# A change to a kernel

A Trainium2 kernel in Tile for eight cores. Each change is traced through the code before it is run; then its result is given, and at the end why.

## The inputs

From the reference program:

~~~python
kernel_name = 'mk_seq_preln_d1_jaxref_r4_5ad24f'
_drawn_inputs = setup_float32
def setup_float32(seed: int=0):
    np.random.seed(seed)
    _w = jnp.asarray
    def _L0_attn_setup():
        import jax, jax.numpy as jnp
        import numpy as np
        EMB = 256
        HEADS = 16
        key = jax.random.key(0)
        ks = jax.random.split(key, 6)
        s = 1.0 / np.sqrt(EMB)
        x = jax.random.normal(ks[0], (2, 512, EMB), dtype=jnp.float32)
        Wk = jax.random.normal(ks[1], (EMB, EMB), dtype=jnp.float32) * s
        Wq = jax.random.normal(ks[2], (EMB, EMB), dtype=jnp.float32) * s
        Wv = jax.random.normal(ks[3], (EMB, EMB), dtype=jnp.float32) * s
        Wo = jax.random.normal(ks[4], (EMB, EMB), dtype=jnp.float32) * s
        bo = jax.random.normal(ks[5], (EMB,), dtype=jnp.float32) * s
        return {'x': x, 'Wk': Wk, 'Wq': Wq, 'Wv': Wv, 'Wo': Wo, 'bo': bo}
    _L0_attn_in = _L0_attn_setup()
    def _L0_ffn_setup():
        import jax, jax.numpy as jnp
        import numpy as np
        B, T, D = (4, 512, 256)
        H, DH, E, SEL = (8, 64, 5, 2)
        def _topk_mask(logits, k):
            _, idx = jax.lax.top_k(logits, k)
            return jnp.sum(jax.nn.one_hot(idx, logits.shape[-1], dtype=logits.dtype), axis=-2)
        key = jax.random.key(0)
        ks = jax.random.split(key, 7)
        s = 0.02
        x = jax.random.normal(ks[0], (B, T, D), dtype=jnp.float32)
        Wq = jax.random.normal(ks[1], (D, H * DH), dtype=jnp.float32) * s
        Wk = jax.random.normal(ks[2], (D, H * DH), dtype=jnp.float32) * s
        Ws = jax.random.normal(ks[3], (D, H * E), dtype=jnp.float32) * s
        Wd = jax.random.normal(ks[4], (D, H * E), dtype=jnp.float32) * s
        Wv = jax.random.normal(ks[5], (E, D, DH), dtype=jnp.float32) * s
        Wo = jax.random.normal(ks[6], (E, DH, D), dtype=jnp.float32) * s
        return {'x': x, 'Wq': Wq, 'Wk': Wk, 'Ws': Ws, 'Wd': Wd, 'Wv': Wv, 'Wo': Wo}
    _L0_ffn_in = _L0_ffn_setup()
    _d = {'L0_attn_x': _L0_attn_in['x'], 'L0_attn_Wk': _L0_attn_in['Wk'], 'L0_attn_Wq': _L0_attn_in['Wq'], 'L0_attn_Wv': _L0_attn_in['Wv'], 'L0_attn_Wo': _L0_attn_in['Wo'], 'L0_attn_bo': _L0_attn_in['bo'], 'L0_ffn_Wq': _L0_ffn_in['Wq'], 'L0_ffn_Wk': _L0_ffn_in['Wk'], 'L0_ffn_Ws': _L0_ffn_in['Ws'], 'L0_ffn_Wd': _L0_ffn_in['Wd'], 'L0_ffn_Wv': _L0_ffn_in['Wv'], 'L0_ffn_Wo': _L0_ffn_in['Wo']}
    _x0 = _d['L0_attn_x']
    _d['L0_attn_x'] = jax.random.normal(jax.random.fold_in(jax.random.key(0), 1), (32, 512, 256), dtype=_x0.dtype)
    del _x0
    return _d
def setup_float32(seed=0):
    import zlib
    import numpy as np
    out = dict(_drawn_inputs(seed))
    spreads = {}
    factors = {'L0_attn_Wk': 2.908,
     'L0_attn_Wq': 2.859,
     'L0_ffn_Wq': 8.0,
     'L0_ffn_Wk': 8.0,
     'L0_ffn_Ws': 6.204,
     'L0_ffn_Wd': 5.668,
     'L0_ffn_Wv': 2.857,
     'L0_ffn_Wo': 2.765}
    for name, (base, spread) in spreads.items():
        noise = np.random.default_rng([zlib.crc32(name.encode()), seed]).standard_normal(out[name].shape)
        drawn = base * np.exp(spread * noise) if base else spread * noise
        out[name] = jnp.asarray(drawn.astype(out[name].dtype))
    for name, factor in factors.items():
        out[name] = (out[name] * factor).astype(out[name].dtype)
    return out
def setup_inputs():
    return {k: jnp.asarray(v).astype(jnp.bfloat16) for k, v in setup_float32(0).items()}
~~~

## The kernel

This version passes the check below.

~~~python
import concourse.tile as tile
import concourse.bass as bass
from concourse import mybir
from concourse.masks import make_identity
dt = mybir.dt
A = mybir.AluOpType
F = mybir.ActivationFunctionType
AX = mybir.AxisListType
BF = dt.bfloat16
FP = dt.float32
HF = dt.float16
NB = 4
LO, HI = 1e-30, 1e30
def input_shard_spec():
    return {}
def kernel(tc, ins, outs):
    nc = tc.nc
    x = ins["L0_attn_x"]
    out = outs[0]
    eps_ln = 1e-5
    from contextlib import ExitStack
    with ExitStack() as es:
        cst = es.enter_context(tc.sbuf_pool(name="cst", bufs=1))
        b2 = es.enter_context(tc.sbuf_pool(name="b2", bufs=2))
        b3 = es.enter_context(tc.sbuf_pool(name="b3", bufs=3))
        x4 = es.enter_context(tc.sbuf_pool(name="x4", bufs=3))
        pp = es.enter_context(tc.sbuf_pool(name="pp", bufs=6))
        psS = es.enter_context(tc.psum_pool(name="psS", bufs=3))
        psM = es.enter_context(tc.psum_pool(name="psM", bufs=2))
        pid = nc.sync.partition_id()
        xt = [cst.tile([128, 4, 256], BF, name=f"x{b}") for b in range(NB)]
        for b in range(1):
            nc.sync.dma_start(out=xt[b][:], in_=x[bass.ds(pid * NB + b, 1)].rearrange("o (p t) d -> p (o t) d", t=4))
        ident = cst.tile([128, 128], BF, name="ident")
        make_identity(nc, ident[:])
        identh = cst.tile([128, 128], HF, name="identh")
        wnat = {}
        natall = b3.tile([128, 2624], HF, name="PR")[:, 0:2048].bitcast(BF).rearrange("p (w c i) -> p w c i", w=4, c=2)
        for i, n in enumerate(["Wk", "Wq", "Wv", "Wo"]):
            wnat[n] = natall[:, i]
            eng = nc.scalar if i % 2 == 0 else nc.sync
            eng.dma_start(out=wnat[n], in_=ins["L0_attn_" + n][:].rearrange("(c p) i -> p c i", p=128))
        for b in range(1, NB):
            nc.sync.dma_start(out=xt[b][:], in_=x[bass.ds(pid * NB + b, 1)].rearrange("o (p t) d -> p (o t) d", t=4))
        bo = cst.tile([128, 256], BF, name="bo")
        nc.sync.dma_start(out=bo[:], in_=ins["L0_attn_bo"][:].unsqueeze(0).broadcast_to([128, 256]))
        wq2 = cst.tile([128, 2, 512], BF, name="wq2")
        nc.sync.dma_start(out=wq2[:], in_=ins["L0_ffn_Wq"][:].rearrange("(c p) n -> p c n", p=128))
        wk2 = cst.tile([128, 2, 512], BF, name="wk2")
        nc.sync.dma_start(out=wk2[:], in_=ins["L0_ffn_Wk"][:].rearrange("(c p) n -> p c n", p=128))
        wvg = cst.tile([128, 2, 400], BF, name="wvg")
        for c in range(2):
            nc.sync.dma_start(out=wvg[:, c, 0:320].rearrange("p (e k) -> p e k", e=5),
                              in_=ins["L0_ffn_Wv"][:, 128 * c:128 * c + 128, :].rearrange("e p k -> p e k"))
        nc.sync.dma_start(out=wvg[:, :, 320:360], in_=ins["L0_ffn_Ws"][:].rearrange("(c p) n -> p c n", p=128))
        nc.sync.dma_start(out=wvg[:, :, 360:400], in_=ins["L0_ffn_Wd"][:].rearrange("(c p) n -> p c n", p=128))
        wo2 = cst.tile([128, 3, 256], BF, name="wo2")
        nc.gpsimd.memset(wo2[:, 2, :], 0.0)
        wo2f = ins["L0_ffn_Wo"][:].rearrange("e k d -> (e k) d")
        nc.sync.dma_start(out=wo2[:, 0:2, :], in_=wo2f[0:256, :].rearrange("(c p) d -> p c d", p=128))
        nc.sync.dma_start(out=wo2[0:64, 2, :], in_=wo2f[256:320, :])
        mhalf = cst.tile([128, 4], FP, name="mhalf")
        nc.gpsimd.memset(mhalf[:], -0.5)
        V1 = [cst.tile([128, 4, 336], HF, name=f"V1_{i}") for i in range(2)]
        V2 = [cst.tile([128, 4, 8, 66], HF, name=f"V2_{i}") for i in range(3)]
        for i in range(2):
            nc.gpsimd.memset(V1[i][:, :, 0:288].rearrange("p t (h d) -> p t h d", d=18)[:, :, :, 16:18], 1.0)
            nc.gpsimd.memset(V1[i][:, :, 288:336], 1.0)
        for i in range(3):
            nc.gpsimd.memset(V2[i][:, :, :, 64:66], 1.0)
        G = cst.tile([128, 2 * NB], FP, name="G")
        ones1 = cst.tile([128, 1], BF, name="ones1")
        nc.gpsimd.memset(ones1[:], 1.0)
        SS = [cst.tile([128, 1344], HF, name=f"SS{i}") for i in range(2)]
        for i in range(2):
            nc.gpsimd.memset(SS[i][:, 1280:1344], 0.0)
        R1 = cst.tile([128, NB + 1, 64], FP, name="R1")
        R2 = cst.tile([128, NB + 1, 32], FP, name="R2")
        wT = {}
        pmask = cst.tile([128, 2], FP, name="pmask")
        st = [dict() for _ in range(NB)]
        from contextlib import nullcontext
        hp = nullcontext
        queue = {"D": [], "P": []}
        order = [0]
        def later(eng, chain, cost, fn, deadline=1000, ready=0):
            order[0] += 1
            queue[eng].append((deadline, order[0], chain, ready, cost, fn))
            queue[eng].sort(key=lambda q: q[:2])
        def pop(eng, now):
            seen = set()
            for q in queue[eng]:
                if q[2] not in seen and q[3] <= now:
                    queue[eng].remove(q)
                    q[5]()
                    return q[4]
                seen.add(q[2])
            return 0
        def pending(chain):
            return any(q[2] == chain for e in "DP" for q in queue[e])
        def flush(chain):
            while pending(chain):
                for e in "DP":
                    for q in [q for q in queue[e] if q[2] == chain]:
                        queue[e].remove(q)
                        q[5]()
        def ln_stats(src, n):
            bs = b3.tile([128, n, 6], FP, name=f"bs{n}")
            mv = b3.tile([128, n, 2], FP, name=f"mv{n}")
            for t in range(n):
                nc.vector.bn_stats(bs[:, t, :], src[t])
            for t in range(n):
                nc.vector.bn_aggr(mv[:, t, :], bs[:, t, :])
            ve = b3.tile([128, n], FP, name=f"ve{n}")
            nc.vector.tensor_scalar(ve[:], mv[:, :, 1], eps_ln, None, A.add)
            rs = b3.tile([128, n], FP, name=f"rs{n}")
            nc.gpsimd.tensor_tensor(rs[:], ve[:], mhalf[:, 0:n], A.pow)
            credit["P"] -= 0.25 * n
            return mv, rs
        def ln_apply(src, n, mv, rs, eng):
            xn = b2.tile([128, n, 256], HF, name=f"xn{n}")
            for t in range(n):
                eng.tensor_scalar(xn[:, t, :], src[t], mv[:, t, 0:1], rs[:, t:t + 1], A.subtract, A.mult)
            if eng is nc.gpsimd:
                credit["P"] -= 0.53 * n
            return xn
        credit = {"E": 0.0, "D": 0.0, "P": 0.0}
        def transpose_all(src, n, name):
            tp = psM.tile([128, 2, 128 * n], HF, name="m")
            for k in range(2):
                for t in range(n):
                    nc.tensor.transpose(tp[:, k, 128 * t:128 * t + 128], src[t][:, 128 * k:128 * k + 128], identh[:])
            d = b2.tile([128, 2, 128 * n], HF, name=name)
            with hp():
                nc.vector.tensor_copy(d[:], tp[:])
            return d
        def prep_first():
            def evac(eng, dst, src):
                if eng is nc.scalar:
                    nc.scalar.activation(dst, src, F.Copy)
                else:
                    eng.tensor_copy(dst, src)
            def wtrans(n, eng):
                tp = psM.tile([128, 2, 256], BF, name="m")
                for c in range(2):
                    for k in range(2):
                        nc.tensor.transpose(tp[:, k, 128 * c:128 * c + 128], wnat[n][:, c, 128 * k:128 * k + 128], ident[:])
                t = cst.tile([128, 2, 256], BF, name=f"wT{n}")
                evac(eng, t[:], tp[:])
                wT[n] = t
            src = [xt[0][:, t, :] for t in range(4)]
            bs = b3.tile([128, 4, 6], FP, name="bs4")
            mv = b3.tile([128, 4, 2], FP, name="mv4")
            for t in range(4):
                nc.vector.bn_stats(bs[:, t, :], src[t])
            for t in range(4):
                nc.vector.bn_aggr(mv[:, t, :], bs[:, t, :])
            ve = b3.tile([128, 4], FP, name="ve4")
            nc.vector.tensor_scalar(ve[:], mv[:, :, 1], eps_ln, None, A.add)
            rs = b3.tile([128, 4], FP, name="rs4")
            nc.gpsimd.tensor_tensor(rs[:], ve[:], mhalf[:], A.pow)
            wtrans("Wk", nc.scalar)
            wtrans("Wq", nc.scalar)
            nc.vector.tensor_copy(identh[:], ident[:])
            for par in range(2):
                nc.vector.tensor_reduce(pmask[:, par:par + 1], ident[:].rearrange("p (s two d) -> p s two d", two=2, d=16)[:, :, par, :], AX.XY, A.add)
            wtrans("Wv", nc.scalar)
            wtrans("Wo", nc.scalar)
            nm = b3.tile([128, 4], FP, name="nm4")
            nc.vector.scalar_tensor_tensor(nm[:], mv[:, :, 0], -1.0, rs[:], A.mult, A.mult)
            xn = b2.tile([128, 4, 256], HF, name="xn4")
            for t in range(4):
                nc.vector.tensor_scalar(xn[:, t, :], src[t], rs[:, t:t + 1], nm[:, t:t + 1], A.mult, A.add)
            tp = [psS.tile([128, 512], HF, name="S") for _ in range(2)]
            for t in range(4):
                for k in range(2):
                    nc.tensor.transpose(tp[k][:, 128 * t:128 * t + 128], xn[:, t, 128 * k:128 * k + 128], identh[:])
            xT = b2.tile([128, 2, 512], HF, name="xT1")
            evac(nc.vector, xT[:, 0, :], tp[0][:])
            evac(nc.scalar, xT[:, 1, :], tp[1][:])
            qT = b2.tile([128, 2, 512], HF, name="q1T")
            kT = b2.tile([128, 2, 2, 512], HF, name="k1T")
            for c in range(2):
                kd = b2.tile([128, 512], HF, name="kd")
                for w, dst, eng in (("Wk", kd[:], nc.vector), ("Wq", qT[:, c, :], nc.scalar)):
                    ps = psM.tile([128, 512], FP, name="m")
                    for k in range(2):
                        nc.tensor.matmul(ps[:], wT[w][:, k, 128 * c:128 * c + 128], xT[:, k, :], start=(k == 0), stop=(k == 1))
                    evac(eng, dst, ps[:])
                for par in range(2):
                    nc.vector.tensor_scalar(kT[:, c, par, :], kd[:], pmask[:, par:par + 1], None, A.mult)
            st[0].update(q1=qT, k1=kT)
            return xT
        def prep_first_v(xT):
            for tp in range(2):
                ps = psM.tile([128, 2, 256], FP, name="m")
                for j in range(2):
                    t = 2 * tp + j
                    for k in range(2):
                        nc.tensor.matmul(ps[:, j, :], xT[:, k, 128 * t:128 * t + 128], wT["Wv"][:, k, :], start=(k == 0), stop=(k == 1))
                with hp():
                    nc.vector.tensor_copy(V1[0][:, 2 * tp:2 * tp + 2, 0:288].rearrange("p t (h d) -> p t h d", d=18)[:, :, :, 0:16], ps[:].rearrange("p t (h d) -> p t h d", d=16))
                yield 0.55, 0.6, 0
        def check(R, slot):
            n = R.free_size()
            t = b2.tile([128, 64], FP, name="chk")
            nc.vector.tensor_scalar(t[:, 0:n], R, LO, None, A.is_ge)
            nc.vector.scalar_tensor_tensor(t[:, 0:n], R, HI, t[:, 0:n], A.is_le, A.mult)
            nc.vector.tensor_reduce(G[:, slot:slot + 1], t[:, 0:n], AX.X, A.min)
        def proj(w, xT, j, dst):
            ps = psM.tile([128, 512], FP, name="m")
            for k in range(2):
                nc.tensor.matmul(ps[:], w[:, k, 128 * j:128 * j + 128], xT[:, k, :], start=(k == 0), stop=(k == 1))
            with hp():
                nc.vector.tensor_copy(dst, ps[:])
        def prep1(b):
            src = [xt[b][:, t, :] for t in range(4)]
            mv, rs = ln_stats(src, 4)
            xn = ln_apply(src, 4, mv, rs, nc.gpsimd)
            yield 0, 1.8, 5
            xT = transpose_all([xn[:, t, :] for t in range(4)], 4, "xT1")
            yield 0.6, 0.65, 1
            qT = b2.tile([128, 2, 512], HF, name="q1T")
            kT = b2.tile([128, 2, 2, 512], HF, name="k1T")
            for c in range(2):
                kd = b2.tile([128, 512], HF, name="kd")
                proj(wT["Wk"], xT, c, kd[:])
                for par in range(2):
                    later("P", ("k", b), 1.05, lambda c=c, par=par, kd=kd: nc.gpsimd.tensor_scalar(kT[:, c, par, :], kd[:], pmask[:, par:par + 1], None, A.mult), need[("p", b)])
                yield 0.55, 0.6, 0
                proj(wT["Wq"], xT, c, qT[:, c, :])
                yield 0.55, 0.6, 0
                ps = psM.tile([128, 2, 256], FP, name="m")
                for j in range(2):
                    t = 2 * c + j
                    for k in range(2):
                        nc.tensor.matmul(ps[:, j, :], xT[:, k, 128 * t:128 * t + 128], wT["Wv"][:, k, :], start=(k == 0), stop=(k == 1))
                with hp():
                    nc.vector.tensor_copy(V1[b % 2][:, 2 * c:2 * c + 2, 0:288].rearrange("p t (h d) -> p t h d", d=18)[:, :, :, 0:16], ps[:].rearrange("p t (h d) -> p t h d", d=16))
                yield 0.55, 0.6, 0
            st[b].update(q1=qT, k1=kT)
        def resid(b):
            st[b]["x2"] = x4.tile([128, 4, 256], FP, name="x2")
            for hf in range(2):
                later("P", ("r", b), 1.1, lambda hf=hf: nc.gpsimd.tensor_tensor(st[b]["x2"][:, 2 * hf:2 * hf + 2, :], xt[b][:, 2 * hf:2 * hf + 2, :], bo[:].unsqueeze(1).broadcast_to([128, 2, 256]), A.add), 0)
        def mid(b, hf):
            O1 = st[b]["O1"]
            ts = (2 * hf, 2 * hf + 1)
            if hf == 0:
                resid(b)
                st[b]["mo"] = b3.tile([128, 4, 40, 2], HF, name="mo")
            x2, mo = st[b]["x2"], st[b]["mo"]
            credit["P"] -= pop("P", now[0]) if hf == 0 else 0
            oT = transpose_all([O1[:, t, :] for t in ts], 2, "oT")
            yield 0.3, 0.35, 1
            flush(("r", b))
            ps = psM.tile([128, 2, 256], FP, name="m")
            for j in range(2):
                for k in range(2):
                    nc.tensor.matmul(ps[:, j, :], oT[:, k, 128 * j:128 * j + 128], wT["Wo"][:, k, :], start=(k == 0), stop=(k == 1))
            with hp():
                nc.vector.tensor_tensor(x2[:, ts[0]:ts[1] + 1, :], ps[:], x2[:, ts[0]:ts[1] + 1, :], A.add)
            yield 0.8, 0.6, 0
            src = [x2[:, t, :] for t in ts]
            mv, rs = ln_stats(src, 2)
            yield 0, 1.0, 2
            xn = ln_apply(src, 2, mv, rs, nc.vector)
            yield 0, 0.6, 1
            xT = transpose_all([xn[:, j, :] for j in range(2)], 2, "xT2")
            yield 0.3, 0.35, 1
            xv = b2.tile([128, 2, 320], HF, name="xv")
            gl = b2.tile([128, 2, 16, 5], FP, name="gl")
            for j in range(2):
                ps = psM.tile([128, 400], FP, name="m")
                for k in range(2):
                    nc.tensor.matmul(ps[:], xT[:, k, 128 * j:128 * j + 128], wvg[:, k, :], start=(k == 0), stop=(k == 1))
                with hp():
                    nc.vector.tensor_copy(gl[:, j, :, :], ps[:, 320:400].rearrange("p (g e) -> p g e", e=5))
                    nc.vector.tensor_scalar(xv[:, j, :], ps[:, 0:320], 0.5, None, A.mult)
                yield 0.45, 0.55, 0
            yield 0, 0, 1
            glf = gl[:].rearrange("p t g e -> p (t g) e")
            th = b2.tile([128, 2, 40], FP, name="th")
            nc.scalar.activation(th[:], gl[:, :, 0:8, :], F.Tanh, scale=0.5)
            m1 = b2.tile([128, 32], FP, name="m1")
            eq = b2.tile([128, 32, 5], FP, name="eq")
            m1b = m1[:].unsqueeze(2).broadcast_to([128, 32, 5])
            msk = b2.tile([128, 2, 80], HF, name="msk")
            wv = b2.tile([128, 2, 40, 2], HF, name="wv")
            ch, dl = ("v", b, hf), need[("m", b, hf)]
            def top_a():
                nc.vector.tensor_reduce(m1[:], glf, AX.X, A.max)
                nc.vector.tensor_tensor(eq[:], glf, m1b, A.is_equal)
            def top_b():
                nc.vector.scalar_tensor_tensor(eq[:], eq[:], -1e30, glf, A.mult, A.add)
                nc.vector.tensor_reduce(m1[:], eq[:], AX.X, A.max)
            def top_c():
                nc.vector.tensor_tensor(msk[:].rearrange("p t (g e) -> p (t g) e", e=5), glf, m1b, A.is_ge)
                for j in range(2):
                    nc.vector.scalar_tensor_tensor(wv[:, j, :, :], th[:, j, :].unsqueeze(2).broadcast_to([128, 40, 2]), 1.0,
                                                   msk[:, j, 0:40].unsqueeze(2).broadcast_to([128, 40, 2]), A.add, A.mult)
            later("D", ch, 0.5, top_a, dl)
            later("D", ch, 0.5, top_b, dl)
            later("D", ch, 0.55, top_c, dl)
            if hf == 0:
                st[b]["qk2"] = b3.tile([128, 4, 2, 512], HF, name="qk2")
            qk2 = st[b]["qk2"]
            def vtile(j):
                t = {}
                def alloc():
                    t["pr"] = b3.tile([128, 2624], HF, name="PR")[:, 0:2560].rearrange("p (h e k) -> p h e k", h=8, e=5)
                def adds():
                    pr = t["pr"]
                    e, sp = ("D", 0.45) if (b, ts[j]) == (3, 3) else ("P", 1.1)
                    eng = nc.vector if e == "D" else nc.gpsimd
                    s1 = b2.tile([128, 8, 2, 64], HF, name="s1")
                    s2 = b2.tile([128, 8, 64], HF, name="s2")
                    for hh in range(2):
                        later(e, ch, sp, lambda hh=hh: eng.tensor_tensor(s1[:, 4 * hh:4 * hh + 4], pr[:, 4 * hh:4 * hh + 4, 0:2, :], pr[:, 4 * hh:4 * hh + 4, 2:4, :], A.add), dl)
                    later(e, ch, sp, lambda: eng.tensor_tensor(s2[:], s1[:, :, 0, :], s1[:, :, 1, :], A.add), dl)
                    later(e, ch, sp, lambda: eng.tensor_tensor(V2[b % 3][:, ts[j], :, 0:64], s2[:], pr[:, :, 4, :], A.add), dl)
                moe_prod(lambda: t["pr"], lambda: xv[:, j, :].rearrange("p (e k) -> p e k", e=5).unsqueeze(1).broadcast_to([128, 8, 5, 64]), lambda: wv[:, j, :, :],
                         ch, dl, alloc, adds)
            vtile(0)
            vtile(1)
            later("D", ch, 0.16, lambda: nc.vector.tensor_copy(mo[:, ts[0]:ts[1] + 1], msk[:, :, 40:80].unsqueeze(3).broadcast_to([128, 2, 40, 2])), dl)
            for p in range(4):
                ps = psM.tile([128, 2, 256], FP, name="m")
                for i, w in enumerate((wq2, wk2)):
                    for k in range(2):
                        nc.tensor.matmul(ps[:, i, :], w[:, k, 128 * p:128 * p + 128], xT[:, k, :], start=(k == 0), stop=(k == 1))
                nc.vector.tensor_copy(qk2[:, p, :, 256 * hf:256 * hf + 256], ps[:])
                yield 0.55, 0.6, 0
        def moe_prod(pr, a, w, chain, deadline, before, after):
            def piece(h0, h1):
                if h0 == 0:
                    before()
                nc.vector.tensor_tensor(pr()[:, h0:h1].rearrange("p h e (a b) -> p h e a b", b=2),
                                        a()[:, h0:h1].rearrange("p h e (a b) -> p h e a b", b=2),
                                        w()[:, 5 * h0:5 * h1].rearrange("p (h e) b -> p h e b", e=5).unsqueeze(3).broadcast_to([128, h1 - h0, 5, 32, 2]), A.mult)
                if h1 == 8:
                    after()
            for h0, h1, c in ((0, 3, 0.57), (3, 6, 0.57), (6, 8, 0.4)):
                later("D", chain, c, lambda h0=h0, h1=h1: piece(h0, h1), deadline)
        def fin(b, cc, half, mode):
            O2, mo, x2, y = st[b]["O2"], st[b]["mo"], st[b]["x2"], st[b]["y"]
            src, t_ = {}, {}
            ch = ("f", b, half)
            dl = now[0] + 16
            flush(("v", b, half))
            def prod(t):
                def alloc():
                    pr = src[t] = t_[t] = b3.tile([128, 2624], HF, name="PR")
                    if mode == "pe":
                        nc.vector.memset(pr[:, 2560:2624], 0.0)
                def after():
                    if mode != "pe":
                        pr = src[t]
                        ss = SS[t % 2]
                        src[t] = ss
                        for hh in range(2):
                            later(*(("P", ch, 1.3) if mode == "pool" else ("D", ch, 0.4)), lambda hh=hh: (nc.gpsimd if mode == "pool" else nc.vector).tensor_tensor(ss[:, 640 * hh:640 * hh + 640], pr[:, 640 * hh:640 * hh + 640], pr[:, 1280 + 640 * hh:1280 + 640 * hh + 640], A.add), dl)
                moe_prod(lambda: t_[t][:, 0:2560].rearrange("p (h e k) -> p h e k", h=8, e=5), lambda: O2[:, t, :, :].unsqueeze(2).broadcast_to([128, 8, 5, 64]),
                         lambda: mo[:, t, :, :], ch, dl, alloc, after)
            nh = 8 if mode == "pe" else 4
            t0, t1 = 2 * half, 2 * half + 1
            prod(t0)
            prod(t1)
            yield "wait", ch, 2 if mode == "pool" else 0
            uts = {}
            for t in (t0, t1):
                tp = psM.tile([128, 3, 128], FP, name="m")
                for k in range(3):
                    for h in range(nh):
                        nc.tensor.matmul(tp[:, k, :], src[t][:, 320 * h + 128 * k:320 * h + 128 * k + 128], identh[:], start=(h == 0), stop=(h == nh - 1))
                uT = uts[t] = b2.tile([128, 3, 128], HF, name="uT")
                if b >= 3:
                    nc.scalar.activation(uT[:], tp[:], F.Copy)
                else:
                    nc.vector.tensor_copy(uT[:], tp[:])
                yield 0.07 * 3 * nh, 0.5, 1
            if b != SAFE:
                yield "next"
            ps = psM.tile([128, 2, 256], FP, name="m")
            for t in (t0, t1):
                for k in range(3):
                    nc.tensor.matmul(ps[:, t - t0, :], uts[t][:, k, :], wo2[:, k, :], start=(k == 0), stop=(k == 2))
            if (b, half) == (3, 1):
                nc.vector.tensor_reduce(yl[:, 512:513], G[:], AX.X, A.min)
                nc.vector.tensor_copy(yl[:, 513:514], yl[:, 512:513])
                ydst, pay = yl[:, 0:512].rearrange("p (t d) -> p t d", t=2), yl[:]
            else:
                ydst = y[:, t0:t1 + 1, :]
                pay = ydst.rearrange("p t d -> p (t d)")
            nc.vector.tensor_tensor(ydst, ps[:], x2[:, t0:t1 + 1, :], A.add)
            yield 0.8, 0.6, 0
            if b == SAFE:
                return
            ov = out[:].rearrange("(r b) (p t) d -> b p r t d", b=NB, t=4)[b]
            if b >= 2:
                i = 2 * (b - 2) + half
                dst, sem = every3[i], cc.sems[2 + i]
                cc.remote_dma_broadcast_einops(dst[:], pay, remote_sem=sem, repeat="R p f -> S p R f")
                yield 0, 0, 3
                cc.wait_inc(sem, 16, acquire=[dst[:]])
                nc.sync.dma_start(out=ov[:, :, t0:t1 + 1, :], in_=dst[:, :, 0:512].rearrange("p r (t d) -> p r t d", t=2))
            elif half == 1:
                cc.remote_dma_broadcast_einops(every[b][:], y[:].rearrange("p t d -> p (t d)"), remote_sem=cc.sems[b], repeat="R p f -> S R p f")
                yield 0, 0, 4
                cc.wait_inc(cc.sems[b], 16, acquire=[every[b][:]])
                nc.sync.dma_start(out=out[:].rearrange("(r b) (p t) d -> b r p (t d)", b=NB, t=4)[b], in_=every[b][:])
        class A1:
            def __init__(self, b, c, par, qt):
                self.b, self.c, self.par, self.qt = b, c, par, qt
            def S(self):
                b, c, par, qt = self.b, self.c, self.par, self.qt
                if "O1" not in st[b]:
                    st[b]["O1"] = b2.tile([128, 4, 256], HF, name="O1")
                qT, kT = st[b]["q1"], st[b]["k1"]
                S = [psS.tile([128, 2, 4, 128], FP, name="S") for _ in range(2)]
                for kt in range(4):
                    for s in range(4):
                        nc.tensor.matmul(S[s // 2][:, s % 2, kt, :], kT[32 * s:32 * s + 32, c, par, 128 * kt:128 * kt + 128],
                                         qT[32 * s:32 * s + 32, c, 128 * qt:128 * qt + 128], start=True, stop=True)
                self.P = []
                for i in range(2):
                    p = pp.tile([128, 2, 4, 128], BF, name="P")
                    nc.scalar.activation(p[:], S[i][:], F.Exp, scale=1.0 / 16.0)
                    self.P.append(p)
            def PV(self):
                b, c, par, qt = self.b, self.c, self.par, self.qt
                acc = psM.tile([128, 4, 64], FP, name="m")
                for s in range(4):
                    h = 8 * c + 2 * s + par
                    for kt in range(4):
                        nc.tensor.matmul(acc[:, s, :], self.P[s // 2][:, s % 2, kt, :], V1[b % 2][:, kt, 18 * h:18 * h + 64],
                                         start=(kt == 0), stop=(kt == 3))
                o = ((c * 2 + par) * 4 + qt) * 4
                r = R1[:, b, o:o + 4]
                dst = st[b]["O1"][:, qt, 128 * c:128 * c + 128].rearrange("p (s two d) -> p s two d", two=2, d=16)[:, :, par, :]
                nc.vector.reciprocal(r, acc[:, :, 16])
                nc.vector.tensor_tensor(dst, acc[:, :, 0:16], r.unsqueeze(2).broadcast_to([128, 4, 16]), A.mult)
        class A2:
            def __init__(self, b, qh, p):
                self.b, self.qh, self.p = b, qh, p
            def S(self):
                b, qh, p = self.b, self.qh, self.p
                if "O2" not in st[b]:
                    st[b]["O2"] = b3.tile([128, 4, 8, 64], HF, name="O2")
                    st[b]["y"] = b2.tile([128, 4, 256], BF, name="y")
                qk2 = st[b]["qk2"]
                self.P = []
                for kh in range(2):
                    S = psS.tile([128, 2, 2, 256], FP, name="S")
                    for k in range(2):
                        for h in range(2):
                            kt = 2 * kh + k
                            nc.tensor.matmul(S[:, h, k, :], qk2[64 * h:64 * h + 64, p, 1, 128 * kt:128 * kt + 128],
                                             qk2[64 * h:64 * h + 64, p, 0, 256 * qh:256 * qh + 256], start=True, stop=True)
                    pt = pp.tile([128, 2, 2, 256], BF, name="P")
                    nc.scalar.activation(pt[:], S[:], F.Exp, scale=0.125)
                    self.P.append(pt)
            def PV(self):
                b, qh, p, P = self.b, self.qh, self.p, self.P
                o = (qh * 4 + p) * 4
                acc = psM.tile([128, 2, 2, 65], FP, name="m")
                for h in range(2):
                    for j in range(2):
                        for kt in range(4):
                            nc.tensor.matmul(acc[:, j, h, :], P[kt // 2][:, h, kt % 2, 128 * j:128 * j + 128], V2[b % 3][:, kt, 2 * p + h, 0:65],
                                             start=(kt == 0), stop=(kt == 3))
                r = R2[:, b, o:o + 4].rearrange("p (t s) -> p t s", t=2)
                with hp():
                    nc.vector.reciprocal(r, acc[:, :, :, 64])
                    nc.vector.tensor_tensor(st[b]["O2"][:, 2 * qh:2 * qh + 2, 2 * p:2 * p + 2, :], acc[:, :, :, 0:64],
                                            r.unsqueeze(3).broadcast_to([128, 2, 2, 64]), A.mult)
        a1 = lambda b: [("a1", b, A1(b, c, par, qt)) for qh in range(2) for c in range(2) for par in range(2) for qt in (2 * qh, 2 * qh + 1)]
        a2 = lambda b: [("a2", b, A2(b, qh, p)) for qh in range(2) for p in range(4)]
        phases = a1(0) + a1(1) + a2(0) + a1(2) + a2(1)[:4] + a1(3) + a2(1)[4:] + a2(2) + a2(3)
        LAG = 2
        now = [0]
        SAFE = 4
        need = {}
        for i, (kind, b, ph) in enumerate(phases):
            for key in ([("p", b)] if kind == "a1" else [("m", b, 0), ("m", b, 1)]):
                need.setdefault(key, i if kind == "a1" else i - 3)
        for key in (("p", SAFE), ("m", SAFE, 0), ("m", SAFE, 1)):
            need[key] = 1000
        every = [nc.dram_tensor(f"ev{b}", [8, 128, 1024], BF) for b in range(2)]
        every3 = [cst.tile([128, 8, 512 + 2 * (i == 3)], BF, name=f"ev3_{i}") for i in range(4)]
        yl = cst.tile([128, 514], BF, name="yl")
        with tc.collective(replica_groups=[list(range(8))], shared_outs=[e[:] for e in every + every3], sems=6) as cc:
            threads = []
            done = set()
            def start(key, gen, delay):
                threads.append([key, gen, now[0] + delay, need.get(key, now[0] + 20), None, 0])
                threads.sort(key=lambda t: t[3])
            def step(th):
                try:
                    r = next(th[1])
                    if r == "next":
                        fins.pop(0)
                        if fins:
                            start(*fins[0])
                        return 0, 0
                    if r[0] == "wait":
                        th[4], th[5] = r[1], r[2]
                        return 0, 0
                    pe, dve, delay = r
                    th[2] = now[0] + delay
                    return pe, dve
                except StopIteration:
                    threads.remove(th)
                    done.add(th[0])
                    if th[0] == ("p", 0):
                        start(("p", 1), prep1(1), 3)
                    return 0, 0
            def ready(th):
                if th[4] is not None:
                    if pending(th[4]):
                        return False
                    th[4], th[2] = None, now[0] + th[5]
                return th[2] <= now[0]
            fins = []
            a2done = set()
            def aux():
                while credit["E"] > 0 and credit["D"] > 0:
                    for th in threads:
                        if ready(th):
                            pe, dve = step(th)
                            credit["E"] -= pe
                            credit["D"] -= dve
                            if dve:
                                credit["D"] -= pop("D", now[0])
                            break
                    else:
                        break
                for e in "DP":
                    while credit[e] > 0:
                        c = pop(e, now[0])
                        if not c:
                            break
                        credit[e] -= c
            def finish(key):
                while fins and fins[0][0] == key:
                    th = [t for t in threads if t[0] == key][0]
                    if th[4] is not None:
                        flush(th[4])
                        th[4] = None
                    step(th)
            def drain(key):
                while key not in done:
                    th = [t for t in threads if t[0] == key][0]
                    if th[4] is not None:
                        flush(th[4])
                        th[4] = None
                    step(th)
            with tc.manual_schedule(engines={mybir.EngineType.PE, mybir.EngineType.Activation, mybir.EngineType.DVE, mybir.EngineType.Pool}):
                xT0 = prep_first()
                start(("p", 0), prep_first_v(xT0), 0)
                n = len(phases)
                i = -1
                while i < n + LAG or threads:
                    i += 1
                    now[0] = i
                    credit["E"] = min(credit["E"], 0.3) + 0.9
                    credit["D"] = min(credit["D"], 0.6) + 2.2
                    credit["P"] = min(credit["P"], 0.6) + 1.9
                    if i < n:
                        kind, b, ph = phases[i]
                        for key in ([("p", b)][:b] if kind == "a1" else [("m", b, 0), ("m", b, 1)]):
                            drain(key)
                        if kind == "a1":
                            flush(("k", b))
                        ph.S()
                    j = i - LAG
                    if i == 1:
                        drain(("p", 0))
                    if 0 <= j < n:
                        kind, b, ph = phases[j]
                        if kind == "a2":
                            for hf in range(2):
                                flush(("v", b, hf))
                        credit["D"] -= pop("D", now[0])
                        ph.PV()
                        credit["D"] -= 0.25 if kind == "a1" else 0.45
                        credit["D"] -= pop("D", now[0])
                        if kind == "a1" and ph.qt % 2 == 1 and ph.c == 1 and ph.par == 1:
                            while fins and fins[0][0][1] <= b - 3:
                                finish(fins[0][0])
                            start(("m", b, ph.qt // 2), mid(b, ph.qt // 2), 1)
                            if ph.qt == 3 and b < 2:
                                start(("p", b + 2), prep1(b + 2), 1)
                        if kind == "a1" and ph.qt == 3 and ph.c == 1 and ph.par == 1:
                            later("D", ("g", b, 0), 0.4, lambda b=b: check(R1[:, b, :], 2 * b))
                        if kind == "a2" and ph.p == 3 and ph.qh == 1:
                            if b < 3:
                                later("D", ("g", b, 1), 0.4, lambda b=b: check(R2[:, b, :], 2 * b + 1))
                            else:
                                for g in [("g", k, m) for k in range(4) for m in range(2)]:
                                    flush(g)
                                check(R2[:, b, :], 2 * b + 1)
                        if kind == "a2" and ph.p == 3:
                            fins.append((("f", b, ph.qh), fin(b, cc, ph.qh, "pool" if b < 2 else "pe"), 1))
                            if len(fins) == 1:
                                start(*fins[0])
                    aux()
        def safe_rows(lhsT, rhs, scale, put):
            S = psS.tile([128, 512], FP, name="S")
            nc.tensor.matmul(S[:], lhsT, rhs, start=True, stop=True)
            mx = b2.tile([128, 1], FP, name="mx")
            nc.vector.tensor_reduce(mx[:], S[:], AX.X, A.max)
            nc.vector.tensor_scalar(mx[:], mx[:], -scale, None, A.mult)
            e = b2.tile([128, 512], HF, name="kd")
            nc.scalar.activation(e[:], S[:], F.Exp, bias=mx[:], scale=scale)
            tp = psM.tile([128, 4, 128], HF, name="m")
            for kt in range(4):
                nc.tensor.transpose(tp[:, kt, :], e[:, 128 * kt:128 * kt + 128], identh[:])
            put(tp)
        def safe_a1(ph):
            qT, kT = st[SAFE]["q1"], st[SAFE]["k1"]
            ph.P = [pp.tile([128, 2, 4, 128], BF, name="P")[:].bitcast(HF) for _ in range(2)]
            for s in range(4):
                safe_rows(qT[32 * s:32 * s + 32, ph.c, 128 * ph.qt:128 * ph.qt + 128], kT[32 * s:32 * s + 32, ph.c, ph.par, :], 1.0 / 16.0,
                          lambda tp: nc.vector.tensor_copy(ph.P[s // 2][:, s % 2], tp[:]))
        def safe_a2(ph):
            qk2 = st[SAFE]["qk2"]
            ph.P = [pp.tile([128, 2, 2, 256], BF, name="P")[:].bitcast(HF) for _ in range(2)]
            def put(tp, h, j):
                for kh in range(2):
                    nc.vector.tensor_copy(ph.P[kh][:, h, :, 128 * j:128 * j + 128], tp[:, 2 * kh:2 * kh + 2, :])
            for h in range(2):
                for j in range(2):
                    q0 = 256 * ph.qh + 128 * j
                    safe_rows(qk2[64 * h:64 * h + 64, ph.p, 0, q0:q0 + 128], qk2[64 * h:64 * h + 64, ph.p, 1, :], 0.125,
                              lambda tp: put(tp, h, j))
        def run(gen):
            for r in gen:
                for chain in (("k", SAFE), ("r", SAFE), ("v", SAFE, 0), ("v", SAFE, 1), ("f", SAFE, 0), ("f", SAFE, 1)):
                    flush(chain)
        gm = cst.tile([128, 1], FP, name="gm")
        bad = cst.tile([128, 1], BF, name="bad")
        badi = cst.tile([1, 1], dt.int32, name="badi")
        nc.vector.tensor_reduce(gm[:], every3[3][:, :, 512], AX.X, A.min)
        nc.vector.tensor_scalar(bad[:], gm[:], -1.0, 1.0, A.mult, A.add)
        pb = psM.tile([1, 1], FP, name="m")
        nc.tensor.matmul(pb[:], bad[:], ones1[:], start=True, stop=True)
        nc.vector.tensor_copy(badi[:], pb[:])
        flag = nc.values_load(badi[0:1, 0:1], min_val=0, max_val=128)
        with tc.If(flag > 0):
            with tc.For_i(0, 8 * NB, 1) as i:
                xs = b2.tile([128, 4, 256], BF, name="y")
                nc.sync.dma_start(out=xs[:], in_=x[bass.ds(i, 1)].rearrange("o (p t) d -> p (o t) d", t=4))
                xt.append(xs)
                st.append({"O1": b2.tile([128, 4, 256], HF, name="O1")})
                run(prep1(SAFE))
                for _, _, ph in a1(SAFE):
                    safe_a1(ph)
                    ph.PV()
                for hf in range(2):
                    run(mid(SAFE, hf))
                ys = b2.tile([128, 4, 256], BF, name="y")
                st[SAFE].update(O2=b3.tile([128, 4, 8, 64], HF, name="O2"), y=ys)
                for _, _, ph in a2(SAFE):
                    safe_a2(ph)
                    ph.PV()
                for half in range(2):
                    run(fin(SAFE, None, half, "pe"))
                nc.sync.dma_start(out=out[bass.ds(i, 1)].rearrange("o (p t) d -> p (o t) d", t=4), in_=ys[:])
~~~

## The check

Each version is built for the chip and then run in the instruction-level simulator with its race detector on. The run must end, and the outputs must be finite and agree with the reference within bounds. A version can fail by a data race, a semaphore race, a deadlock, NaN or inf, wrong values, a read of memory that it has not written, or a refusal by the build. The simulator fills memory that was never written with NaN and refuses most reads of bytes that still belong to an earlier tile. Tile gives a tile its slot at its first write; tiles of one tag take their slots in the order in which the code first writes them, while other ready work may be reordered; a deadlock over slots is found when the kernel is built.

## Change 1, to the kernel above

~~~diff
--- before.py
+++ after.py
@@ -311,14 +311,15 @@
                     t["pr"] = b3.tile([128, 2624], HF, name="PR")[:, 0:2560].rearrange("p (h e k) -> p h e k", h=8, e=5)
                 def adds():
                     pr = t["pr"]
-                    e, sp = ("D", 0.45) if (b, ts[j]) == (3, 3) else ("P", 1.1)
+                    put = (lambda e, c, sp, fn, dl: fn()) if (b, hf) == (3, 1) else later
+                    e, sp = ("D", 0.45) if (b, hf) == (3, 1) else ("P", 1.1)
                     eng = nc.vector if e == "D" else nc.gpsimd
                     s1 = b2.tile([128, 8, 2, 64], HF, name="s1")
                     s2 = b2.tile([128, 8, 64], HF, name="s2")
                     for hh in range(2):
-                        later(e, ch, sp, lambda hh=hh: eng.tensor_tensor(s1[:, 4 * hh:4 * hh + 4], pr[:, 4 * hh:4 * hh + 4, 0:2, :], pr[:, 4 * hh:4 * hh + 4, 2:4, :], A.add), dl)
-                    later(e, ch, sp, lambda: eng.tensor_tensor(s2[:], s1[:, :, 0, :], s1[:, :, 1, :], A.add), dl)
-                    later(e, ch, sp, lambda: eng.tensor_tensor(V2[b % 3][:, ts[j], :, 0:64], s2[:], pr[:, :, 4, :], A.add), dl)
+                        put(e, ch, sp, lambda hh=hh: eng.tensor_tensor(s1[:, 4 * hh:4 * hh + 4], pr[:, 4 * hh:4 * hh + 4, 0:2, :], pr[:, 4 * hh:4 * hh + 4, 2:4, :], A.add), dl)
+                    put(e, ch, sp, lambda: eng.tensor_tensor(s2[:], s1[:, :, 0, :], s1[:, :, 1, :], A.add), dl)
+                    put(e, ch, sp, lambda: eng.tensor_tensor(V2[b % 3][:, ts[j], :, 0:64], s2[:], pr[:, :, 4, :], A.add), dl)
                 moe_prod(lambda: t["pr"], lambda: xv[:, j, :].rearrange("p (e k) -> p e k", e=5).unsqueeze(1).broadcast_to([128, 8, 5, 64]), lambda: wv[:, j, :, :],
                          ch, dl, alloc, adds)
             vtile(0)
@@ -476,7 +477,7 @@
                                             r.unsqueeze(3).broadcast_to([128, 2, 2, 64]), A.mult)
         a1 = lambda b: [("a1", b, A1(b, c, par, qt)) for qh in range(2) for c in range(2) for par in range(2) for qt in (2 * qh, 2 * qh + 1)]
         a2 = lambda b: [("a2", b, A2(b, qh, p)) for qh in range(2) for p in range(4)]
-        phases = a1(0) + a1(1) + a2(0) + a1(2) + a2(1)[:4] + a1(3) + a2(1)[4:] + a2(2) + a2(3)
+        phases = a1(0) + a1(1) + a2(0) + a1(2) + a2(1) + a1(3) + a2(2) + a2(3)
         LAG = 2
         now = [0]
         SAFE = 4
@@ -563,7 +564,7 @@
                 while i < n + LAG or threads:
                     i += 1
                     now[0] = i
-                    credit["E"] = min(credit["E"], 0.3) + 0.9
+                    credit["E"] = min(credit["E"], 0.3) + 0.95
                     credit["D"] = min(credit["D"], 0.6) + 2.2
                     credit["P"] = min(credit["P"], 0.6) + 1.9
                     if i < n:
~~~

### Trace

1. The diff, hunk by hunk.
 - `adds()` gets `put`: for `(b, hf) == (3, 1)` the four adds of a tile are issued at once on `nc.vector`; other halves still go through `later`. Touched: tags `s1`, `s2`, `PR`, and `V2[0]` at `ts` 2 and 3. Formerly only tile 3 used the Vector engine, through its queue.
 - `phases` places all of `a2(1)` before `a1(3)`. Touched: the trace order of every tile of batches 1 and 3, the `need` values, and the start of `fin(1, 1)`.
 - `credit["E"]` grows by 0.95 a trip instead of 0.9. It only paces `aux()`.

2. Legality of the new calls. `put(e, ch, sp, lambda..., dl)` has five positional arguments, and `lambda e, c, sp, fn, dl: fn()` takes five. `later` has signature `(eng, chain, cost, fn, deadline, ready)`, so it also fits. The operands of the adds are HF tiles in SBUF over all 128 partitions, legal for the Vector engine, and the (3,3) tile already had this form. The name is local to `adds`; the other `put` belongs to `safe_a2`. In the fallback `b` is 4, so `later` is chosen and `run` flushes it.

3. Data order of the inline adds. `adds` is called from `piece` when `h1 == 8`, after the third product, so all of `pr` is written. Then s1 (two halves), s2 and the `V2` write follow on one engine. The Trainium skill's Vector page warns that DRAIN does not make a same-engine read-after-write safe; here the tiles come from pools, and Tile generates those semaphores. No hand-made wait was removed.

4. New indices. a1(0) 0-15, a1(1) 16-31, a2(0) 32-39, a1(2) 40-55, a2(1) 56-63, a1(3) 64-79, a2(2) 80-87, a2(3) 88-95. The total is still 96. `need`: p3 = 64 (was 60); m1 = 53, m2 = 77, m3 = 85, all unchanged.

5. Does every `drain(key)` find its thread? `[t for t in threads if t[0] == key][0]` fails if the thread has not been started. p3 starts when PV of phase 31 is traced, i = 33, and is drained at 64. m(3,0) starts at j = 71, i = 73; m(3,1) at j = 79, i = 81; both are drained at i = 88. m(2,1) starts at i = 57 and is drained by 80; m(1,1) at 33, before 56. All exist. m(3,1) has seven trips instead of eleven, but `drain` ignores its delays and emits the rest before `ph.S()` reads `qk2`.

6. Are V values ready for a2(3)? Its first PV is i = 90, preceded by `flush(("v", b, hf))` for both halves. The inline adds run inside the flushed pieces, so `V2[0]` is written in trace before PV reads it. Its former readers, PV of a2(0), ended at j = 39.

7. Rotating tiles. `O1(3)` is first written at i = 66; `O1(1)` was last read by mid(1,1), drained by 56. `x2(3)`, `mo(3)` and `qk2(3)` (three buffers) replace batch 0, whose fins are queued at 37 and 41, long before mid(3,0) runs at 74. `q1T`/`k1T` of batch 3 replace those of batch 1, whose last S was i = 31, while prep1(3) starts at 33. `V1[1]` likewise follows PV at j = 31. `y(2)` replaces `y(0)`. No reader of an old tile is left behind its successor.

8. Can `PR` (three slots) deadlock? A Vector write that needs a fourth slot while the reader of an older one is traced later would stall for good if that reader in turn waits for Vector work behind the write, as PE can when it needs Vector to free `psM`. Pool adds cost 4.4 per v tile against 1.9 a trip: by estimate v(2,0) tile 1 is read by about 64, so v tile 1, fin t0 and fin t1 make three. fin(1,1) begins only after fin(1,0) reaches `yield "next"`, around 72, when v(2,1) is nearly done; in the old order it came at i = 81 among the tail's tiles. The load there is lighter now.

9. The tail, where the new code matters. v(3,0) is queued near 81; its two tiles need 8.8 of Pool credit, done near 86 or 87. fin(2,0) starts at 86 in mode "pe" and holds two slots until its PE matmuls. At i = 88 the drain queues v(3,1) with deadline 85, ahead of any fin piece still queued. Tile 0 of v(3,1) takes the third slot. Would tile 1 need a fourth? Its predecessor's last reader is the V2 add, already traced on the Vector engine by `put`, so that slot frees before tile 1's first product. The inline form closes the likely case. The margin left is Pool finishing v(3,0); an exact credit count is not formed here.

10. `s1` and `s2` mix Pool tiles of (3,0) with Vector tiles of (3,1). If a Pool add of (3,0) is traced after a Vector one, each tile takes its slot at first write and has its readers right behind. At most one Pool tile can be half consumed, so two buffers suffice.

11. Collective and PSUM. The broadcast order stays batch 0, batch 1, then (2,0) to (3,1), since `fins` is first-in first-out; each `cc.sems` index is used once. `psS` takes 3 × 2 banks and `psM` 2 × 1, eight as before. SBUF tags and shapes are unchanged. `G` slots are all written: the `("g", k, m)` chains are flushed before the last `check`.

12. Weighing. Values, indices and waits close. The riskiest new access is tile 1 of v(3,1) writing `PR` while fin(2,0) holds two slots; the inline `put` closes it. What remains is a slot deadlock from shifted pacing, possible but not shown. The forecast is a pass.

Verdict before the run: it passes the check (chance of passing: 75 in 100).

### Result

The version passed the check.

## Why change 1 passed

A near version deadlocked:

~~~text
concourse.bass_interp.DeadlockException: Deadlock detected!
Tile PR_5005 (needed by I-5006, InstTensorTensor from kernel.py::338) is waiting for a slot of tag 'PR' (without tag= or offset=, a tile's tag is its name) of pool 'b3' (bufs=3); all of that tag's slots are held by PR_4874, PR_4879, PR_4966.
If the tiles on a line above must be live at the same time, raise bufs= for their tag or give some of them another tag.
Core 0, ins I-5021, InstTensorTensor from kernel.py::338 deadlocked waiting for instruction I-5006, InstTensorTensor from kernel.py::338 to start in instruction I-5021
[cut]
~~~

From that version to this one:

~~~diff
--- before.py
+++ after.py
@@ -312,4 +312,5 @@
                 def adds():
                     pr = t["pr"]
+                    put = (lambda e, c, sp, fn, dl: fn()) if (b, hf) == (3, 1) else later
                     e, sp = ("D", 0.45) if (b, hf) == (3, 1) else ("P", 1.1)
                     eng = nc.vector if e == "D" else nc.gpsimd
@@ -317,7 +318,7 @@
                     s2 = b2.tile([128, 8, 64], HF, name="s2")
                     for hh in range(2):
-                        later(e, ch, sp, lambda hh=hh: eng.tensor_tensor(s1[:, 4 * hh:4 * hh + 4], pr[:, 4 * hh:4 * hh + 4, 0:2, :], pr[:, 4 * hh:4 * hh + 4, 2:4, :], A.add), dl)
-                    later(e, ch, sp, lambda: eng.tensor_tensor(s2[:], s1[:, :, 0, :], s1[:, :, 1, :], A.add), dl)
-                    later(e, ch, sp, lambda: eng.tensor_tensor(V2[b % 3][:, ts[j], :, 0:64], s2[:], pr[:, :, 4, :], A.add), dl)
+                        put(e, ch, sp, lambda hh=hh: eng.tensor_tensor(s1[:, 4 * hh:4 * hh + 4], pr[:, 4 * hh:4 * hh + 4, 0:2, :], pr[:, 4 * hh:4 * hh + 4, 2:4, :], A.add), dl)
+                    put(e, ch, sp, lambda: eng.tensor_tensor(s2[:], s1[:, :, 0, :], s1[:, :, 1, :], A.add), dl)
+                    put(e, ch, sp, lambda: eng.tensor_tensor(V2[b % 3][:, ts[j], :, 0:64], s2[:], pr[:, :, 4, :], A.add), dl)
                 moe_prod(lambda: t["pr"], lambda: xv[:, j, :].rearrange("p (e k) -> p e k", e=5).unsqueeze(1).broadcast_to([128, 8, 5, 64]), lambda: wv[:, j, :, :],
                          ch, dl, alloc, adds)
~~~

`PR` has three slots, and tile 1 of v(3,1) is the riskiest taker. `vtile(0)` and `vtile(1)` queue all products first. `adds()` runs only in the last piece of tile 0, so anything it passes to `later("D", ...)` gets a higher `order[0]` at the same deadline and sorts behind tile 1's products; `flush`, which walks a snapshot of the queue, keeps that order.

The near version did this. Its message shows a product (`nc.vector.tensor_tensor(pr()[:, h0:h1]...`) needing PR_5005 while PR_4874, PR_4879 and PR_4966 hold the slots. PR_4966 is likely tile 0 of v(3,1), whose Vector adds stood behind the blocked product. The other two are likely fin(2,0)'s tiles: their ids differ by five, which fits a memset and three products, and PE reads them.

Here `put` runs `fn()` at once for `(b, hf) == (3, 1)`, so all four adds of tile 0 precede tile 1's first product on the Vector engine and the slot comes free without help from later Vector work. In the kernel before, tile 2's adds went to Pool, so its release did not stand behind tile 3's products on the Vector queue.

The deciding rule, that a tile keeps its slot until its readers are done and a new tile waits at its first write, comes from the message and the stated check. The simulator pass settles nothing about the chip.

The trace in hindsight. The forecast was right, and step 9 decided it: `put` traces tile 0's V2 add before tile 1's first product. The step did not state why the queued form fails, namely that tile 1's products already stand ahead of tile 0's adds.

One false detail: step 2, "the other `put` belongs to `safe_a2`"; `safe_rows` also has a parameter `put`, so there are two others, both harmless.

The recounted need values (64, 53, 77, 85) and trips (33, 73, 81, 86, 88) hold. Step 8 ("around 72") and step 9 (v(3,0) done "near 86 or 87") rested on estimates of credit. The pass settles step 12's doubt about a slot deadlock for this pacing. No step rested on left-out lines.

To carry over. When readers of a rotating tile move onto its writer's own in-order engine, check that they are traced before that engine's next write needing a slot of the tag; a queue that appends them late can put them behind it.
